# A change to a kernel

A Trainium2 kernel in raw Bass. Each change is traced through the code before it is run; then its result is given, and at the end why.

## The inputs

The reference program's inputs, by name, type and shape:

~~~text
x: float32 [8, 256, 128]
ctx_512: float32 [8, 1601, 64]
L0_xattn_Wk: float32 [128, 128]
L0_xattn_bk: float32 [128]
L0_xattn_Wq: float32 [128, 128]
L0_xattn_bq: float32 [128]
L0_xattn_Wv: float32 [128, 128]
L0_xattn_bv: float32 [128]
L0_xattn_Wck: float32 [64, 128]
L0_xattn_bck: float32 [128]
L0_xattn_Wcq: float32 [128, 128]
L0_xattn_bcq: float32 [128]
L0_xattn_Wcv: float32 [64, 128]
L0_xattn_bcv: float32 [128]
L0_xattn_Wp: float32 [128, 128]
L0_xattn_bp: float32 [128]
L0_ffn_kernel: float32 [128, 128]
L0_ffn_bias: float32 [128]
L0_ffn_a: float32 [128, 16]
L0_ffn_b: float32 [16, 128]
L1_xattn_ln1_g: float32 [128]
L1_xattn_ln1_b: float32 [128]
L1_xattn_ln2_g: float32 [128]
L1_xattn_ln2_b: float32 [128]
L1_xattn_a1_wq: float32 [16, 128, 32]
L1_xattn_a1_wk: float32 [16, 128, 32]
L1_xattn_a1_wv: float32 [16, 128, 32]
L1_xattn_a1_li1_w: float32 [512, 128]
L1_xattn_a1_li1_b: float32 [128]
L1_xattn_a1_lnx_g: float32 [128]
L1_xattn_a1_lnx_b: float32 [128]
L1_xattn_a1_lny_g: float32 [128]
L1_xattn_a1_lny_b: float32 [128]
L1_xattn_a1_ln3_g: float32 [128]
L1_xattn_a1_ln3_b: float32 [128]
L1_xattn_a1_li2_w: float32 [128, 512]
L1_xattn_a1_li2_b: float32 [512]
L1_xattn_a1_li3_w: float32 [512, 128]
L1_xattn_a1_li3_b: float32 [128]
L1_xattn_a2_wq: float32 [16, 128, 32]
L1_xattn_a2_wk: float32 [16, 64, 32]
L1_xattn_a2_wv: float32 [16, 64, 32]
L1_xattn_a2_li1_w: float32 [512, 128]
L1_xattn_a2_li1_b: float32 [128]
L1_xattn_a2_lnx_g: float32 [128]
L1_xattn_a2_lnx_b: float32 [128]
L1_xattn_a2_lny_g: float32 [64]
L1_xattn_a2_lny_b: float32 [64]
L1_xattn_a2_ln3_g: float32 [128]
L1_xattn_a2_ln3_b: float32 [128]
L1_xattn_a2_li2_w: float32 [128, 512]
L1_xattn_a2_li2_b: float32 [512]
L1_xattn_a2_li3_w: float32 [512, 128]
L1_xattn_a2_li3_b: float32 [128]
L1_ffn_W1: float32 [512, 128]
L1_ffn_b1: float32 [512]
L1_ffn_W2: float32 [128, 512]
L1_ffn_b2: float32 [128]
L2_xattn_Wq: float32 [128, 128]
L2_xattn_bq: float32 [128]
L2_xattn_Wk: float32 [64, 128]
L2_xattn_bk: float32 [128]
L2_xattn_Wv: float32 [64, 128]
L2_xattn_bv: float32 [128]
L2_ffn_w_shared_in: float32 [128, 256]
L2_ffn_w_shared_out: float32 [128, 128]
L2_ffn_w1_shared: float32 [128, 256]
L2_ffn_w2: float32 [8, 128, 128]
L2_ffn_w_gate: float32 [128, 8]
L2_ffn_gate_bias: float32 [8]
L3_xattn_Wq: float32 [128, 128]
L3_xattn_Wkv: float32 [256, 64]
L3_xattn_Wo: float32 [128, 128]
L3_ffn_w_gate: float32 [352, 128]
L3_ffn_w_up: float32 [352, 128]
L3_ffn_w_down: float32 [128, 352]
~~~

## The kernel

This version passes the check below. Parts that the changes do not touch are left out, as marked.

~~~python
from contextlib import ExitStack
import numpy as np
import concourse.bass as bass
from concourse import mybir
F32 = mybir.dt.float32
BF16 = mybir.dt.bfloat16
I32 = mybir.dt.int32
ALU = mybir.AluOpType
ACT = mybir.ActivationFunctionType
AX_X = mybir.AxisListType.X
RMAX = bass.bass_isa.ReduceOp.max
RADD = bass.bass_isa.ReduceOp.add
P = 128
B = 8
S = 256
QT = S // P
# ... lines 17 to 20 left out
LC = 1601
KT = -(-LC // P)
LCP = KT * P
# ... lines 24 to 31 left out
        self.ctx = ctx
        self.made = 0
        sb = self.sb
        self.x = sb("x_res", [P, NT, C])
        self.ps = ctx.enter_context(nc.psum_tensor("ps", [P, 8, BANK], F32))
        self.ident = sb("ident", [P, P])
# ... lines 38 to 44 left out
    def sb(self, name, shape, dt=F32, ctx=None):
        self.made += 1
        return (ctx or self.ctx).enter_context(self.nc.sbuf_tensor(f"{name}_{self.made}", shape, dt))
def sems(nc, ctx, *names, start=0):
    made = [ctx.enter_context(nc.semaphore(n)) for n in names]
    if start:
        for s in made:
            nc.gpsimd.sem_inc(s, start)
    def clear_all():
        nums = sorted(s.num for s in made)
        while nums:
            n = 1
            while n < len(nums) and nums[n] == nums[0] + n:
                n += 1
            nc.gpsimd.sem_clear(range(nums[0], nums[0] + n))
            nums = nums[n:]
    ctx.callback(clear_all)
    return made
# ... lines 63 to 108 left out
def normalized(nc, k, src, xn, outs, loads=(), src_dram=None, keys=None, project=False):
    with ExitStack() as ctx:
        stats_done, aggr_done, var_ready, rstd_ready, normed, turned, taken, loaded = sems(
# ... lines 112 to 179 left out
def project_ffn(nc, k, y, wp, bp, wf, bf, xn, xt):
    order = [("y", 0), ("y", 1), ("y", 2), ("n", 0), ("y", 3), ("n", 1), ("n", 2), ("n", 3)]
    nth = {step: i for i, step in enumerate(order)}
    with ExitStack() as ctx:
        turned, taken, summed, added = sems(nc, ctx, "turned", "taken", "summed", "added")
# ... lines 185 to 188 left out
        def _(pe):
            for i, (kind, c) in enumerate(order):
                src, w, bias = (y, wp, bp) if kind == "y" else (xn, wf, bf)
                bank = k.ps[:, 2 + i % 3, :]
# ... lines 193 to 243 left out
def norms(nc, k, src, twice, g_row, b_row, gb, x1, xn, outs, loads=()):
    factor, eps = (1.0 + EPS, EPS * EPS) if twice else (1.0, EPS)
    with ExitStack() as ctx:
        spread, copied, turned, taken, scaled, shifted, loaded = sems(nc, ctx, "spread", "copied", "turned", "taken",
# ... lines 248 to 325 left out
def mlp(nc, k, src, gb, w2, b2, w3, b3, func, xn, xt, big, out, add, sums=(), ternary=()):
    with ExitStack() as ctx:
        turned, taken, hid_full, hid_done, summed, added = sems(nc, ctx, "turned", "taken", "hid_full", "hid_done",
# ... lines 329 to 338 left out
        plan = [("turn", 0), ("turn", 1), ("up", 0), ("turn", 2), ("up", 1), ("down", 0), ("turn", 3), ("up", 2),
                ("down", 1), ("up", 3), ("down", 2), ("down", 3)]
        @block.tensor
        def _(pe):
            for kind, c in plan:
# ... lines 344 to 364 left out
                else:
                    bank = k.ps[:, 6 + c % 2, :]
# ... lines 367 to 428 left out
def transpose(nc, k, src, c, dsts):
    with ExitStack() as ctx:
        turned, taken = sems(nc, ctx, "turned", "taken")
        block = ctx.enter_context(nc.Block())
        @block.tensor
        def _(pe):
            for q in range(NT // 4):
                for i in range(4):
                    ins = pe.transpose(k.ps[0:c, q, P * i:P * i + P], src(4 * q + i), k.ident[:])
                ins.then_inc(turned, 1)
        @block.scalar
        def _(act):
            for q in range(NT // 4):
                act.wait_ge(turned, q + 1)
                for dst, g, b in dsts:
                    out = dst[0:c, BANK * q:BANK * q + BANK]
                    if g is None:
                        act.activation(out, k.ps[0:c, q, :], ACT.Copy).then_inc(taken, 1)
                    else:
                        act.activation(out, k.ps[0:c, q, :], ACT.Identity, scale=g, bias=b).then_inc(taken, 1)
def linear_tokens(nc, k, n, terms, bias, out, add=None):
    per = min(NT, BANK // n)
    groups = NT // per
    with ExitStack() as ctx:
# ... lines 453 to 455 left out
        def _(pe):
            for g in range(groups):
                bank = k.ps[:, g, 0:n * per]
# ... lines 459 to 501 left out
def heads_plan():
# ... lines 503 to 507 left out
    plan = []
    for r in range(-2, SG // 3 + 3):
        for kind, ahead, i in period:
# ... lines 511 to 519 left out
    slot, ring = {}, {}
    for step in plan:
        if step[0] in ("project", "scores"):
            slot[step] = len(slot)
        elif step[0] in ("max", "neg", "out"):
            ring[step] = len(ring)
    return plan, slot, ring
def self_heads(nc, k, causal, scale, xq, xk, wq, wk, wv, qb, kb, vb, w1, b1, x, xo, loads=()):
    plan, slot, ring = heads_plan()
    with ExitStack() as ctx:
        def sb(name, shape, dt=F32):
            return k.sb(name, shape, dt, ctx)
# ... lines 532 to 536 left out
        ot = sb("ot", [P, 2, 4, S])
        rden = sb("rden", [P, S])
# ... lines 539 to 544 left out
        s_full, s_free, ring_full, ring_free, pv_done, summed, divided, o_free, kept, cut, half = sems(
# ... lines 546 to 551 left out
        def wait(eng, sem, count):
            if count > 0:
                eng.wait_ge(sem, count)
        def wait_filled(eng, step):
            eng.wait_ge(s_full, slot[step] + 1)
        def wait_drained(eng, step):
            eng.wait_ge(s_free, slot[step] + 1)
        def wait_ring(eng, step):
            eng.wait_ge(ring_full, ring[step] + 1)
        def wait_consumed(eng, step):
            eng.wait_ge(ring_free, ring[step] + 1)
# ... lines 563 to 735 left out
        def _(pool):
# ... lines 737 to 751 left out
            for kind, n in plan:
                if kind == "max":
                    while done < SG and (4 * done + 3) // 3 == n:
# ... lines 755 to 759 left out
                        neg = mx[:, at:at + 4, :].rearrange("p j q -> p q j")
# ... lines 761 to 780 left out
def cross_attention(nc, k, split, nh, d, scale, ctx_t, q_in, wq, wk, wv, y, ctx_tokens=None):
# ... lines 782 to 787 left out
    no = nh // og
# ... lines 789 to 808 left out
    turns = lambda g: [("q_turn", g)] + ([("k_turn", g, 0), ("k_turn", g, 1)] if split else [])
# ... lines 810 to 858 left out
    use = {s: n for n, s in enumerate(ring_steps)}
# ... lines 860 to 866 left out
    with ExitStack() as ctx:
        def sb(name, shape, dt=F32):
            return k.sb(name, shape, dt, ctx)
# ... lines 870 to 872 left out
        ot = sb("ot", [P, ow])
        if apart:
            acc, ones_col = sb("prob_sums", [P, 2, 4 * S]), sb("ones_col", [P, 1])
        rden = sb("rden", [P, QT, og])
# ... lines 877 to 893 left out
        a_in, b_in, cleared, set_up, q_in_place, parts, ring_full, free0, free1 = sems(
# ... lines 895 to 902 left out
        def ring(step, dt=F32):
            bank = k.ps[:, use[step] % 2, :]
            return bank if dt == F32 else bank.bitcast(dt)
        def wait_ring_reuse(pe, b, step):
            u = use[step]
            pe.wait_ge(ring_free[u % 2], START + b * (per // 2) + u // 2)
        def wait_consumed(eng, b, step):
            u = use[step]
            eng.wait_ge(ring_free[u % 2], START + b * (per // 2) + u // 2 + 1)
# ... lines 912 to 917 left out
        def pair(u):
# ... lines 919 to 958 left out
        def _(pool):
# ... lines 960 to 974 left out
            def emit(i0, steps):
                for off, step in steps:
# ... lines 977 to 989 left out
                    elif kind == "place_max":
# ... lines 991 to 993 left out
                        neg = negm[:, g, :].rearrange("p (q h) -> p q h", q=QT)
# ... lines 995 to 1017 left out
        def _(pe):
            def emit(i0, steps):
                for off, step in steps:
# ... lines 1021 to 1119 left out
                    elif kind == "weigh":
                        a, _, squares = group(g)
                        if g == 0 and nv:
                            pe.wait_ge(s_free, START + nsu * b + nv)
                        if g % gps == 0:
                            pe.wait_ge(o_free, START + no * b + a + 1)
                        pe.wait_ge(s_free, START + nsu * b + nv + g + 1)
# ... lines 1127 to 1131 left out
                        ins.then_inc(pv_done, 1)
# ... lines 1133 to 1149 left out
        def _(act):
            def emit(i0, steps):
                for off, step in steps:
# ... lines 1153 to 1157 left out
                    if kind == "keys":
# ... lines 1159 to 1161 left out
                        act.activation(kf[:, 4 * g:4 * g + n, :], ring(step)[:, 0:C * n].rearrange(
                            "p (t c) -> p t c", c=C), ACT.Copy).then_inc(free, 1)
                    elif kind == "queries":
                        qt, n = quses[g]
                        if common:
                            act.activation(qtok[:, qt, 0, :], ring(step)[:, 0:R], ACT.Copy).then_inc(free, 1)
                        else:
                            act.activation(qtok[:, qt, n // CC:n // CC + BANK // CC, 0:CC],
                                           ring(step).rearrange("p (h c) -> p h c", c=CC),
                                           ACT.Copy).then_inc(free, 1)
                    elif kind == "q_turn" and not split:
                        act.activation(qhh_t[:, g % 2, :], ring(step, BF16)[:, 0:hb * S],
                                       ACT.Copy).then_inc(q_half, 1)
                        act.activation(qlo_t[0:CC, g % 2, :], ring(step, BF16)[0:CC, hb * S:2 * hb * S],
                                       ACT.Copy).then_inc(free, 1)
                    elif kind == "k_turn":
                        lo, hi = 8 * P * step[2], min(8 * P * step[2] + 8 * P, LC)
                        act.activation(kt[:, g, lo:hi], ring(step, BF16)[:, 0:hi - lo], ACT.Copy).then_inc(free, 1)
                    elif kind == "max_turn" and not split:
                        act.activation(q2[0:R, g, :], ring(step)[0:R, 0:hb * S], ACT.Copy).then_inc(free, 1)
                    elif kind == "values":
                        act.wait_ge(s_full, START + nsu * b + g + 1)
# ... lines 1184 to 1191 left out
                        act.activation(dst, src, ACT.Copy).then_inc(s_free, 1)
                    elif kind == "scores":
                        u = nv + g
                        act.wait_ge(s_full, START + nsu * b + u + 1)
                        act.wait_ge(pv_done, START + ns * b + max(g - 1, 0))
# ... lines 1197 to 1201 left out
                        act.activation(pr[0:m, g % 2, 0:n], pair(u)[0:m, 0:n], ACT.Exp,
                                       scale=scale).then_inc(s_free, 1)
# ... lines 1204 to 1206 left out
        def _(dve):
            def emit(i0, steps):
                for off, step in steps:
# ... lines 1210 to 1270 left out
                    elif kind == "weigh" and apart:
                        a, tiles, _ = group(g)
                        m = min(P, LC - P * tiles[-1])
                        dve.wait_ge(s_free, START + nsu * b + nv + g + 1)
# ... lines 1275 to 1280 left out
                    elif kind == "take":
                        if apart:
                            dve.wait_ge(summed, START + no * b + g + 1)
                        else:
                            dve.wait_ge(pv_done, START + ns * b + gps * (g + 1))
                        dve.wait_ge(y_full, START + no * b + g)
                        dve.tensor_copy(ot[:], obank).then_inc(o_free, 1)
                    elif kind == "turn":
                        dve.wait_ge(y_full, START + no * b + g + 1)
                        yb = ybank[:, 0:S].rearrange("p (q j n) -> p q j n", q=QT, j=og)
                        if apart:
                            sums = ybank[:, S:2 * S].rearrange("p (q j n) -> p q j n", q=QT, j=og)[:, :, :, 0]
                        else:
                            sums = yb[:, :, :, d]
                        dve.reciprocal(rden[:], sums).then_inc(rden_ready, 1)
                        dve.wait_ge(rden_ready, START + no * b + g + 1)
                        for qt in range(QT):
                            o = y[:, bass.ds(QT * b + qt, 1), d * og * g:d * og * (g + 1)]
                            dve.tensor_tensor(
                                o.rearrange("p t (j n) -> p (t j) n", n=d), yb[:, qt, :, 0:d],
                                rden[:, qt, :].rearrange("p (j n) -> p j n", n=1).broadcast_to([P, og, d]),
                                ALU.mult).then_inc(y_half if qt == 0 else y_free, 1)
# ... lines 1303 to 1310 left out
KPIECE = (0, 1, 0, 1, 2, 0)
QPIECE = (0, 0, 1, 1, 0, 2)
PROWS = 8 * PIECES
SROWS = PROWS + 2
GH = 8
GT = 4
# ... lines 1317 to 1323 stand in the diff
        sb = lambda name, shape, dt=F32: k.sb(name, shape, dt, ctx)
        self.ctx_s = sb("ctx_s", [P, 2, LC])
        self.kf = sb("kf", [P, LC])
        self.kp = [sb(f"k{i}", [P, LC], BF16) for i in range(3)]
        self.kt0 = sb("kt0", [P, GH, LC], BF16)
        self.qp = [sb(f"q{i}", [P, TOK], BF16) for i in range(3)]
# ... lines 1330 to 1336 left out
class FirstKeys:
    def __init__(self, nc, ctx, tiles, wk, ctx_dram, wk_dram):
        self.tiles, self.wk = tiles, wk
        self.loads = [(wk, wk_dram), (tiles.ctx_s[0:CC, 0, :], ctx_dram)]
        self.ctx_in, self.ones_set, self.filled, self.drained, self.cut, self.sent = sems(
# ... lines 1342 to 1354 left out
    def drain(self, act, k):
        for c, (lo, hi) in enumerate(CHUNKS):
            act.wait_ge(self.filled, c + 1)
            act.activation(self.tiles.kf[:, lo:hi], k.ps[:, 4 + c, 0:hi - lo], ACT.Copy).then_inc(self.drained, 1)
# ... lines 1359 to 1373 left out
def first_queries(nc, k, keys, tiles, xt, wcq, bcq, y, w, at, b):
    rounder = 1.5 * 2.0 ** 23
    qf = y.rearrange("p t c -> p (t c)")
    with ExitStack() as ctx:
        m, mt, s, r = (k.sb(n, shape, F32, ctx) for n, shape in (("qm", [P, 1]), ("qmt", [1, 1]), ("qs", [P, 1]),
                                                                 ("qr", [P, 1])))
        turned, spread, lora, dve_step, filled, drained, cut = sems(nc, ctx, "turned", "spread", "lora", "dve_step",
# ... lines 1381 to 1383 left out
        def _(pe):
# ... lines 1385 to 1388 left out
            pe.transpose(k.ps[0:1, 0, 0:P], m[:], k.ident[:]).then_inc(turned, 1)
# ... lines 1390 to 1397 left out
        def _(dve):
# ... lines 1399 to 1402 left out
            dve.tensor_scalar(s[:], k.ps[:, 2, 0:1], 1.0 / 7.0, 0.0, ALU.mult, ALU.add).then_inc(dve_step, 1)
            dve.wait_ge(dve_step, 3)
            dve.reciprocal(r[:], s[:]).then_inc(dve_step, 1)
            dve.wait_ge(dve_step, 4)
            dve.tensor_scalar(w, w, r[:], rounder, ALU.mult, ALU.add).then_inc(dve_step, 1)
# ... lines 1408 to 1410 left out
            dve.tensor_scalar(w, w, -8.0, s[:], ALU.max, ALU.mult).then_inc(dve_step, 1)
# ... lines 1412 to 1426 left out
def split_plan(ready):
    slots, steps = [], [(-89.0, ("ones",)), (-90.0 if ready else -69.7, ("ctx", 1))]
    if not ready:
        slots += [(-80.0, ("qproj", 0))] + [(-71.0 + c, ("qproj", c)) for c in range(1, 4)]
        steps += [(-69.9, ("qsplit", 0)), (-69.8, ("qsend", 0)), (3, ("qsplit", 1))]
        steps += [(36 + 2.9 * i, ("qsend", 1, i)) for i in range(2 * PIECES)]
    for b in range(B):
        at = PER * (b - 1)
        if b >= 2:
            steps.append((at - 34, ("ctx", b)))
        if b >= 1:
            first, apart = (at - 9.5, 1.5) if b == 1 else (at - 22.5, 1)
            slots += [(first + apart * c, ("kproj", b, c)) for c in range(4)]
            steps += [(first + 5.5 + 2.4 * i, ("ksplit", b, i)) for i in range(4)]
            for a in range(GT):
                steps += [(first + 15.5 + 8 * a + 0.65 * i, ("ksend", b, a, i)) for i in range(2 * PIECES)]
        first, apart = (-19.5, 2) if b == 0 else (at + 9.5, 1)
        slots += [(first + apart * s, ("vproj", b, s)) for s in range(5)]
    for n in range(NG):
        lo = KT * (n - 1) - LEAD
# ... lines 1447 to 1452 stand in the diff
    for i, (_, step) in enumerate(slots):
        work += LENGTH[step[0]]
        done.append([work])
        if i >= 2 and slots[i - 2][1][0] == "scores":
            work += LENGTH["weigh"]
        done[i].append(work)
    points = [(i, half) for i in range(len(slots)) for half in range(2)]
    items = {point: [] for point in points}
    for n in range(NG):
        lo = KT * (n - 1) - LEAD
        begin, end = [next(i for i in range(len(slots)) if i + 1 == len(slots) or slots[i + 1][0] - 1 > t)
                      for t in (lo, lo + KT)]
        mine = [point for point in points if begin <= point[0] < end]
        low, high = done[begin - 1][1] if begin else 0.0, done[end - 1][1]
# ... lines 1467 to 1493 stand in the diff
            if skip:
                skip = False
                continue
# ... lines 1497 to 1503 stand in the diff
def split_cross(nc, k, scale, tiles, ctx_t, xt, wq, wk, wv, y):
    plan, slot, ring = split_plan(wq is None)
    maxes = {}
    for s in plan:
        if s[0] == "max":
            maxes.setdefault(s[1], []).append(s)
    with ExitStack() as ctx:
        def sb(name, shape, dt=F32):
            return k.sb(name, shape, dt, ctx)
        ctx_s, kf, kp, qp, qs = tiles.ctx_s, tiles.kf, tiles.kp, tiles.qp, tiles.qs
        kt = (tiles.kt0, sb("kt1", [P, GH, LC], BF16))
        qf = y.rearrange("p t c -> p (t c)")
# ... lines 1516 to 1528 stand in the diff
        kt_in = [sems(nc, ctx, *[f"kt_in{u}_{a}" for a in range(GT)]) for u in range(2)]
        ring_free, q_cut = (free_pair, free_one), (q_cut0, q_cut1)
        ctx_in, q_in, neg_in = (ctx_in0, ctx_in1), (q_in0, q_in1), (neg_in0, neg_in1)
        QPART = (slice(0, BANK), slice(BANK, TOK))
        def wait(eng, sem, count):
            if count > 0:
                eng.wait_ge(sem, count)
        def spair(step):
            return k.ps[:, 2 * (slot[step] % 2):2 * (slot[step] % 2) + 2, :]
        def wait_filled(eng, step):
            eng.wait_ge(s_full, slot[step] + 1)
        def wait_drained(eng, step):
            eng.wait_ge(s_free, slot[step] + 1)
        def bank(step, i=0):
            return k.ps[:, 4 + i if ring[step] % 2 == 0 else 6, :]
        def freed(step):
            return ring_free[ring[step] % 2]
        def wait_ring_reuse(pe, step):
            wait(pe, freed(step), ring[step] // 2)
        def wait_ring(eng, step):
            eng.wait_ge(ring_full, ring[step] + 1)
        def wait_consumed(eng, *steps):
            for f in range(2):
                of = [ring[s] for s in steps if ring[s] % 2 == f]
                if of:
                    eng.wait_ge(ring_free[f], max(of) // 2 + 1)
        def item(n, i):
            qt, gg, c, j = i // 16, i // 8 % 2, i // 2 % 4, i % 2
            return j, 2 * (n % GT) + gg, S * (n // GT) + P * qt, min(CH * c, LC - CH)
# ... lines 1558 to 1568 left out
        def _(sp):
            for step in plan:
                kind = step[0]
                if kind == "ctx":
                    b = step[1]
                    if b >= 2:
                        wait_filled(sp, ("vproj", b - 2, 4))
# ... lines 1576 to 1589 left out
                elif kind == "ksend":
                    b, a, i = step[1], step[2], step[3]
                    p, j = sorted(range(PIECES), key=lambda p: KPIECE[p])[i // 2], i % 2
                    if b >= 2 and i == 0:
                        wait_filled(sp, ("scores", PER * (b - 2) + KT * a + KT - 1))
# ... lines 1595 to 1598 left out
                elif kind == "negsend":
                    n = step[1]
                    wait_drained(sp, ("neg", n))
                    for j in range(2):
                        sp.dma_start(qs[CC * j + PROWS:CC * j + SROWS, 2 * (n % GT):2 * (n % GT) + 2,
                                        S * (n // GT):S * (n // GT) + S],
                                     sg[4 * j:4 * j + 4, n % 2, :]).then_inc(neg_in[n % 2], 16)
        @block.tensor
        def _(pe):
            for step in plan:
                kind = step[0]
                if kind == "fill":
                    kind, of = step[1], step[1:]
                    pair = spair(of)
                    wait(pe, s_free, slot[of] - 1)
                    if kind == "qproj":
                        c = of[1]
                        pe.matmul(pair[:, 0, :], wq, xt[:, BANK * c:BANK * c + BANK], start=True,
                                  stop=True).then_inc(s_full, 1)
                    elif kind == "kproj":
                        b, c = of[1], of[2]
# ... lines 1620 to 1623 left out
                        pe.matmul(pair[:, 0, 0:hi - lo], wk[0:R, :], ctx_s[0:R, b % 2, lo:hi], start=True,
                                  stop=True).then_inc(s_full, 1)
                    elif kind == "vproj":
                        b, s = of[1], of[2]
                        for i, t in enumerate(range(3 * s, min(3 * s + 3, KT))):
                            m = min(P, LC - P * t)
                            ins = pe.matmul(pair[0:m, 0, H * 9 * i:H * 9 * i + H * 9],
                                            ctx_s[0:R, b % 2, P * t:P * t + m], wv[0:R, :], start=True, stop=True)
                        ins.then_inc(s_full, 1)
                    elif kind == "neg":
                        n = of[1]
                        pe.wait_ge(cut, 2 * n + 2)
                        for qt in range(QT):
# ... lines 1637 to 1642 stand in the diff
                        b, a = n // GT, n % GT
                        m = min(P, LC - P * t)
                        if u == 0:
                            pe.wait_ge(ones_in, 16 * 4)
                        if t == 0:
                            pe.wait_ge(neg_in[n % 2], 32 * (n // 2) + 32)
                        for jj in range(4):
                            j, g = jj % 2, 2 * a + jj // 2
                            rows = slice(CC * j, CC * j + SROWS)
                            ins = pe.matmul(pair[0:m, j, S * (jj // 2):S * (jj // 2) + S],
                                            kt[b % 2][rows, g, P * t:P * t + m], qs[rows, g, S * b:S * b + S],
                                            start=True, stop=True)
                        ins.then_inc(s_full, 1)
                elif kind == "max":
                    n, i0, count = step[1], step[2], step[3]
                    b, a = n // GT, n % GT
                    if i0 == 0:
                        wait(pe, kt_in[b % 2][a], KT_IN * (b // 2) + KT_IN * (b % 2))
                        if wq is not None:
                            pe.wait_ge(q_in[0 if b < 2 else 1], 16 * 2 * PIECES)
                    wait_ring_reuse(pe, step)
                    for i in range(count):
                        j, g, tok, lo = item(n, i0 + i)
                        rows = slice(CC * j, CC * j + PROWS)
                        ins = pe.matmul(bank(step, i)[:, 0:CH], qs[rows, g, tok:tok + P],
                                        kt[b % 2][rows, g, lo:lo + CH], start=True, stop=True)
                    ins.then_inc(ring_full, 1)
                elif kind == "weigh":
                    u = step[1]
                    n, t = u // KT, u % KT
                    b, a = n // GT, n % GT
                    m = min(P, LC - P * t)
                    if t == 0:
                        if a == 0:
                            wait_drained(pe, ("vproj", b, 4))
                        if n == 0:
                            pe.wait_ge(o_clear, 1)
                        wait(pe, taken, n)
                    wait_drained(pe, ("scores", u))
                    for jj in range(4):
                        j, h = jj % 2, 4 * a + jj
                        at = 2 * S * j + S * (jj // 2)
# ... lines 1685 to 1697 stand in the diff
                kind = step[0]
                if kind == "drain":
                    kind, of = step[1], step[1:]
                    pair = spair(of)
                    if kind == "qproj":
                        o = qf[:, BANK * of[1]:BANK * of[1] + BANK]
                        wait_filled(act, of)
                        act.activation(o, pair[:, 0, :], ACT.Copy).then_inc(s_free, 1)
                    elif kind == "kproj":
                        b, c = of[1], of[2]
                        lo, hi = CHUNKS[c]
                        wait(act, k_cut, 4 * b - 4)
                        wait_filled(act, of)
                        act.activation(kf[:, lo:hi], pair[:, 0, 0:hi - lo], ACT.Copy).then_inc(s_free, 1)
                    elif kind == "vproj":
                        b, s = of[1], of[2]
                        tiles = range(3 * s, min(3 * s + 3, KT))
                        n, m = len(tiles), min(P, LC - P * tiles[-1])
                        wait(act, pv_done, PER * (b - 1))
                        wait_filled(act, of)
                        act.activation(v[0:m, b % 2, 3 * s:3 * s + n, :].rearrange("p t c -> p (t c)"),
                                       pair[0:m, 0, 0:H * 9 * n], ACT.Copy).then_inc(s_free, 1)
                    elif kind == "neg":
                        n = of[1]
                        wait(act, neg_in[n % 2], 32 * (n // 2))
# ... lines 1723 to 1728 stand in the diff
                        wait(act, pv_done, u - 2)
                        wait_filled(act, of)
                        act.activation(pr[0:m, u % 3, :], pair[0:m].rearrange("p a n -> p (a n)"), ACT.Exp,
                                       scale=scale).then_inc(s_free, 1)
                elif kind == "qsend" and step[1] == 0:
                    send_queries(act, 0, (1,))
# ... lines 1735 to 1741 stand in the diff
            o, done = QPART[part], q_cut[part]
            wait_drained(eng, ("qproj", 0 if part == 0 else 3))
            eng.tensor_copy(qp[0][:, o], qf[:, o]).then_inc(done, 1)
            eng.wait_ge(done, 1)
            eng.tensor_tensor(qf[:, o], qf[:, o], qp[0][:, o], ALU.subtract).then_inc(done, 1)
# ... lines 1747 to 1750 left out
        def split_keys(eng, b, i):
            if i == 0:
                wait_drained(eng, ("kproj", b, 3))
                for a in range(GT):
                    wait(eng, kt_in[(b - 1) % 2][a], KT_IN * ((b - 1) // 2) + KT_IN * ((b - 1) % 2))
# ... lines 1756 to 1767 left out
        def _(dve):
            dve.memset(obank, 0.0).then_inc(o_clear, 1)
            for step in plan:
# ... lines 1771 to 1773 left out
                elif kind == "max":
                    n, i0, count = step[1], step[2], step[3]
                    wait(dve, placed, n - 1)
# ... lines 1777 to 1779 left out
                    else:
                        src = bank(step)[:, 0:CH].rearrange("p (a n) -> p a n", a=1)
                    dve.tensor_reduce(mx[:, n % 2, i0:i0 + count], src, AX_X, ALU.max).then_inc(freed(step), 1)
                elif kind == "place":
                    n = step[1]
                    wait_consumed(dve, *maxes[n])
                    wait(dve, cut, 2 * (n - 1))
# ... lines 1787 to 1807 stand in the diff
            pool.memset(kp[2][0:2 * GH, :], 1.0).then_inc(ones_set, 1)
            for step in plan:
                kind = step[0]
                if kind == "qsplit" and step[1] == 1:
                    split_queries(pool, 1)
                elif kind == "ksplit":
                    split_keys(pool, step[1], step[2])
                elif kind == "cut":
                    n = step[1]
                    pool.wait_ge(placed, n + 1)
                    if n >= 2:
                        wait_filled(pool, ("neg", n - 2))
                    neg = negm[:, n % 2, :].rearrange("p (q g j) -> p q j g", q=QT, g=2)
                    out = pc[:, n % 2, :, :].rearrange("p q (j e g) -> p q j e g", j=2, e=2)
# ... lines 1822 to 1827 stand in the diff
def wide_plan():
    period = [("scores", 0, 0), ("max", 1, 2), ("sums", -1), ("qproj", 2), ("take", -1), ("max", 1, 3), ("scores", 0, 1),
              ("weigh", 0, 0), ("max", 1, 4), ("scores", 0, 2), ("weigh", 0, 1), ("max", 1, 5), ("scores", 0, 3),
              ("max", 1, 6), ("weigh", 0, 2), ("scores", 0, 4), ("out", -1), ("weigh", 0, 3), ("max", 1, 7),
              ("scores", 0, 5), ("max", 1, 8), ("weigh", 0, 4), ("scores", 0, 6), ("max", 1, 9), ("kproj", 2),
              ("max", 1, 10), ("weigh", 0, 5), ("max", 2, 0), ("vproj", 1), ("neg", 1), ("weigh", 0, 6), ("max", 2, 1)]
    plan = []
    for n in range(-3, NG + 1):
        for kind, ahead, *part in period:
            g = n + ahead
            if not 0 <= g < NG:
                continue
            if kind == "qproj":
                if g % GT == 0:
                    plan.append((kind, g // GT))
            elif kind == "out":
                if g % GT == GT - 1:
                    plan.append((kind, g // GT))
            else:
                plan.append((kind, g, *part))
    slot, ring = {}, {}
    for step in plan:
        if step[0] in ("scores", "kproj", "vproj", "qproj"):
            slot[step] = len(slot)
        elif step[0] in ("max", "neg", "out"):
            ring[step] = len(ring)
    return plan, slot, ring
def wide_cross(nc, k, scale, ctx_t, xt, wq, wk, wv, w1, b1, x, xo):
    plan, slot, ring = wide_plan()
    with ExitStack() as ctx:
        def sb(name, shape, dt=F32):
            return k.sb(name, shape, dt, ctx)
# ... lines 1860 to 1862 left out
        qt = sb("qt", [P, 2, GT, S])
        pr = sb("probs", [P, NPR, 4, 2, S])
        acc = sb("sums", [P, 2, 4, 2, S])
        ot = sb("ot", [P, 2, GT, S])
        rden = sb("rden", [P, S])
# ... lines 1868 to 1871 left out
        s_full, s_free, ring_full, ring_free, pv_done, added, summed, divided, o_free = sems(
            nc, ctx, "s_full", "s_free", "ring_full", "ring_free", "pv_done", "added", "summed", "divided", "o_free")
        set_up, ctx_in0, ctx_in1, placed, cut = sems(nc, ctx, "set_up", "ctx_in0", "ctx_in1", "placed", "cut")
# ... lines 1875 to 1877 left out
        def wait(eng, sem, count):
            if count > 0:
                eng.wait_ge(sem, count)
        def wait_filled(eng, step):
            eng.wait_ge(s_full, slot[step] + 1)
        def wait_drained(eng, step):
            eng.wait_ge(s_free, slot[step] + 1)
        def wait_ring(eng, step):
            eng.wait_ge(ring_full, ring[step] + 1)
        def wait_consumed(eng, step):
            eng.wait_ge(ring_free, ring[step] + 1)
# ... lines 1889 to 1897 left out
        def _(sp):
            for b in range(B):
                if b >= 2:
                    wait_filled(sp, ("kproj", GT * (b - 2) + GT - 1))
                    wait_filled(sp, ("vproj", GT * (b - 2) + GT - 1))
# ... lines 1903 to 1905 left out
        def _(pe):
            for step in plan:
                kind = step[0]
                if kind == "qproj":
                    b = step[1]
                    wait(pe, s_free, slot[step])
                    for a in range(GT):
                        ins = pe.matmul(sbanks[:, a, 0:S], wq[:, P * a:P * a + P], xt[:, S * b:S * b + S], start=True,
                                        stop=True)
                    ins.then_inc(s_full, 1)
                elif kind == "vproj":
                    n = step[1]
                    b, a = n // GT, n % GT
                    wait(pe, s_free, slot[step])
# ... lines 1920 to 1926 left out
                    ins.then_inc(s_full, 1)
                elif kind == "scores":
                    n, w = step[1], step[2]
                    b, a = n // GT, n % GT
                    wait(pe, s_free, slot[step])
                    if w == 0:
                        wait_consumed(pe, ("neg", n))
                    last = tiles(w)[-1][0]
# ... lines 1935 to 1943 left out
                    ins.then_inc(s_full, 1)
                elif kind == "kproj":
# ... lines 1946 to 1948 left out
                    wait(pe, s_free, slot[step])
# ... lines 1950 to 1953 left out
                    ins.then_inc(s_full, 1)
                elif kind == "max":
                    n, i0 = step[1], step[2]
                    b, a = n // GT, n % GT
                    if i0 == 0:
                        wait_drained(pe, ("kproj", n))
                        wait_drained(pe, ("qproj", b))
                    wait(pe, ring_free, ring[step])
# ... lines 1962 to 1965 left out
                    ins.then_inc(ring_full, 1)
                elif kind == "neg":
# ... lines 1968 to 1971 left out
                    wait(pe, ring_free, ring[step])
# ... lines 1973 to 1975 left out
                    ins.then_inc(ring_full, 1)
                elif kind == "weigh":
                    n, w = step[1], step[2]
                    if w == 0:
                        wait_drained(pe, ("vproj", n))
                        wait(pe, o_free, n)
                    wait_drained(pe, ("scores", n, w))
# ... lines 1983 to 1986 left out
                    ins.then_inc(pv_done, 1)
                elif kind == "sums":
# ... lines 1989 to 1993 left out
                    for w in range(NADD, NW):
                        wait_drained(pe, ("scores", n, w))
# ... lines 1996 to 2000 left out
                elif kind == "out":
                    b = step[1]
                    pe.wait_ge(o_free, GT * b + GT)
                    wait(pe, ring_free, ring[step])
# ... lines 2005 to 2009 left out
                    ins.then_inc(ring_full, 1)
        @block.scalar
        def _(act):
            for step in plan:
                kind = step[0]
                if kind == "qproj":
                    b = step[1]
                    if b >= 2:
                        wait_filled(act, ("scores", GT * (b - 2) + GT - 1, NW - 1))
                    wait_filled(act, step)
                    act.activation(qt[:, b % 2, :, :], sbanks[:, :, 0:S], ACT.Copy).then_inc(s_free, 1)
                elif kind == "vproj":
                    n = step[1]
                    wait(act, pv_done, NW * (n - 1))
# ... lines 2024 to 2096 left out
        def _(pool):
# ... lines 2098 to 2101 left out
            for step in plan:
# ... lines 2103 to 2113 left out
                elif kind == "max" and step[2] == 10:
# ... lines 2115 to 2118 left out
                    neg = negm[:, n % 2, :].rearrange("p (q j) -> p q j", j=4)
# ... lines 2120 to 2135 left out
I = 352
# ... lines 2137 to 2166 left out
def finish(nc, k, y, wo, wall, xn, xt, out):
    plan = [("y", 0), ("wo", 0), ("y", 1), ("wo", 1), ("w", 0), ("n", 0), ("gu", 0), ("y", 2), ("wo", 2), ("n", 1),
            ("gu", 1), ("y", 3), ("wo", 3), ("h", 0), ("down", 0), ("n", 2), ("gu", 2), ("h", 1), ("down", 1), ("n", 3),
            ("gu", 3), ("h", 2), ("down", 2), ("h", 3), ("down", 3)]
    turns = [(kind, c, j) for kind, c in plan if kind in ("y", "n", "h") for j in range(3 if kind == "h" else 1)]
    turn = {t: i for i, t in enumerate(turns)}
# ... lines 2173 to 2176 left out
    with ExitStack() as ctx:
        sb = lambda name, shape: k.sb(name, shape, F32, ctx)
# ... lines 2179 to 2183 left out
        turned, taken, weights_turned, weights_in, wo_done, added, gu_done, silu_done, up_done, gated = sems(
            nc, ctx, "turned", "taken", "weights_turned", "weights_in", "wo_done", "added", "gu_done", "silu_done",
            "up_done", "gated")
        step, scaled, down_done, final, stored = sems(nc, ctx, "step", "scaled", "down_done", "final", "stored")
# ... lines 2188 to 2259 left out
        def _(act):
            for kind, c in plan:
# ... lines 2262 to 2268 left out
                elif kind == "w":
# ... lines 2270 to 2274 left out
                    last = I - 2 * P
# ... lines 2276 to 2284 left out
        def _(dve):
# ... lines 2286 to 2303 left out
            def last(c):
# ... lines 2305 to 2379 left out
def normalize_context(nc, k, ctx_tokens, g_col, b_col, out_t):
    NB = 3
    with ExitStack() as ctx:
        sb = lambda name, shape, n: [k.sb(f"{name}{u}", shape, F32, ctx) for u in range(n)]
# ... lines 2384 to 2386 left out
        padded, stats_done, aggr_done, var_ready, rstd_ready, centered, normed, turned, taken = sems(
# ... lines 2388 to 2390 left out
        last = LC - LCP + P
# ... lines 2392 to 2467 left out
        sb = lambda name, shape: k.sb(name, shape, F32, ctx)
# ... lines 2469 to 2541 left out
    return dict(out=lambda ts: k.x[:, ts, :], add=lambda ts: k.x[:, ts, :])
# ... lines 2543 to 2547 left out
        sb = lambda name, shape, dt=F32: k.sb(name, shape, dt, c0)
# ... lines 2549 to 2578 left out
        sb = lambda name, shape, dt=F32: k.sb(name, shape, dt, c0)
# ... lines 2580 to 2626 left out
        sb = lambda name, shape, dt=F32: k.sb(name, shape, dt, c0)
        xt, qt, yc = sb("xt", [P, TOK]), sb("qt", [P, TOK]), sb("yc", [P, NT, CC])
# ... lines 2629 to 2638 left out
        sb = lambda name, shape, dt=F32: k.sb(name, shape, dt, c0)
# ... lines 2640 to 2657 left out
        sb = lambda name, shape, dt=F32: k.sb(name, shape, dt, c0)
# ... lines 2659 to 2691 left out
def spaced(w, d, width, fill=0.0):
# ... lines 2693 to 2746 left out
~~~

## The check

Each version is built for the chip and then run in the instruction-level simulator with its race detector on. The run must end, and the outputs must be finite and agree with the reference within bounds. A version can fail by a data race, a semaphore race, a deadlock, NaN or inf, wrong values, a read of memory that it has not written, or a refusal by the build. The simulator fills memory that was never written with NaN and refuses most reads of bytes that still belong to an earlier tile.

## Change 1, to the kernel above

~~~diff
--- before.py
+++ after.py
@@ -1317,7 +1317,7 @@
 NG = B * GT
 PER = KT * GT
 LEAD = 8
-LENGTH = dict(scores=0.25, weigh=0.6, qproj=0.9, kproj=0.9, vproj=1.0, neg=0.25)
+LENGTH = dict(scores=0.25, weigh=0.6, qproj=0.9, kproj=0.9, vproj=1.0, neg=0.25, turn=0.4)
 KT_IN = 16 * 2 * PIECES
 class SplitTiles:
     def __init__(self, k, ctx):
@@ -1447,6 +1447,8 @@
         hi = lo + KT
         steps += [(hi, ("place", n)), (hi + 0.1, ("cut", n)), (hi + 4.6, ("negsend", n))]
         slots.append((hi + 4.5, ("neg", n)))
+        if n < NG - 1:
+            slots.append((KT * n + 15.5, ("turn", n)))
     slots = sorted(slots + [(u, ("scores", u)) for u in range(NG * KT)], key=lambda e: e[0])
     steps.sort(key=lambda e: e[0])
     done, work = [], 0.0
@@ -1467,27 +1469,29 @@
         for item in range(32):
             at = low + (high - low) * (item + 0.5) / 32
             items[next(point for point in mine if done[point[0]][point[1]] >= at)].append(("max", n, item))
-    plan, turns = [], []
+    plan = []
     for i, (_, step) in enumerate(slots):
+        last = None
         until = slots[i + 1][0] - 1 if i + 1 < len(slots) else 1e9
         plan.append(("fill",) + step)
         while steps and steps[0][0] < until:
             plan.append(steps.pop(0)[1])
-        plan += items[i, 0] + turns
-        turns = []
+        plan += items[i, 0]
         if i >= 2 and slots[i - 2][1][0] == "scores":
             u = slots[i - 2][1][1]
             plan.append(("weigh", u))
             if u % KT == KT - 1:
-                turns = [("turn", u // KT)]
+                last = u // KT
         plan += items[i, 1]
         if i:
             plan.append(("drain",) + slots[i - 1][1])
-        if turns:
-            plan.append(("take", turns[0][1]))
+        if last is not None:
+            plan.append(("take", last))
     last = NG * KT - 1
-    plan += [("weigh", last - 1), ("drain", "scores", last), ("weigh", last), ("take", NG - 1), ("turn", NG - 1)]
+    plan += [("weigh", last - 1), ("drain", "scores", last), ("weigh", last), ("take", NG - 1),
+             ("fill", "turn", NG - 1), ("drain", "turn", NG - 1)]
     slot = {step: i for i, (_, step) in enumerate(slots)}
+    slot["turn", NG - 1] = len(slots)
     out, ring, skip = [], {}, False
     for step in plan:
         if step[0] == "max":
@@ -1497,7 +1501,7 @@
             wide = len(ring) % 2 == 0 and step[2] < 31
             step = step + (2 if wide else 1,)
             skip = wide
-        if step[0] in ("max", "turn"):
+        if step[0] == "max":
             ring[step] = len(ring)
         out.append(step)
     return out, slot, ring
@@ -1516,13 +1520,13 @@
         v = sb("v_cur", [P, 2, KT, H * 9])
         pr = sb("probs", [P, 3, 4 * S])
         ot = sb("ot", [P, S])
-        rden = sb("rden", [P, QT, 4])
+        raw = sb("raw", [P, 2, QT, 4, 9])
         mx, negm = sb("mx", [P, 2, 32]), sb("negm", [P, 2, 8])
         pc = sb("max_pieces", [P, 2, QT, 8], BF16)
         sg = sb("max_rows", [8, 2, S], BF16)
-        ring_full, free_pair, free_one, s_full, s_free, pv_done, taken, rden_ready, y_half, placed, cut = sems(
-            nc, ctx, "ring_full", "free_pair", "free_one", "s_full", "s_free", "pv_done", "taken", "rden_ready",
-            "y_half", "placed", "cut")
+        ring_full, free_pair, free_one, s_full, s_free, pv_done, taken, divided, placed, cut = sems(
+            nc, ctx, "ring_full", "free_pair", "free_one", "s_full", "s_free", "pv_done", "taken", "divided",
+            "placed", "cut")
         ones_set, ones_in, o_clear, ctx_in0, ctx_in1, q_cut0, q_cut1, q_in0, q_in1, k_cut, neg_in0, neg_in1 = sems(
             nc, ctx, "ones_set", "ones_in", "o_clear", "ctx_in0", "ctx_in1", "q_cut0", "q_cut1", "q_in0", "q_in1",
             "k_cut", "neg_in0", "neg_in1")
@@ -1637,6 +1641,11 @@
                             ins = pe.transpose(pair[:, 0, :].bitcast(BF16)[0:8, P * qt:P * qt + P],
                                                pc[:, n % 2, qt, :], k.identb[:])
                         ins.then_inc(s_full, 1)
+                    elif kind == "turn":
+                        pe.wait_ge(taken, of[1] + 1)
+                        for i in range(QT):
+                            ins = pe.transpose(pair[:, 0, P * i:P * i + P], ot[:, P * i:P * i + P], k.ident[:])
+                        ins.then_inc(s_full, 1)
                     else:
                         u = of[1]
                         n, t = u // KT, u % KT
@@ -1685,13 +1694,6 @@
                         ins = pe.matmul(obank[32 * jj:32 * jj + 9, :], v[0:m, b % 2, t, 9 * h:9 * h + 9],
                                         pr[0:m, u % 3, at:at + S], start=(t == 0), stop=(t == KT - 1))
                     ins.then_inc(pv_done, 1)
-                elif kind == "turn":
-                    n = step[1]
-                    pe.wait_ge(taken, n + 1)
-                    wait_ring_reuse(pe, step)
-                    for i in range(QT):
-                        ins = pe.transpose(bank(step)[:, P * i:P * i + P], ot[:, P * i:P * i + P], k.ident[:])
-                    ins.then_inc(ring_full, 1)
         @block.scalar
         def _(act):
             for step in plan:
@@ -1723,6 +1725,13 @@
                         wait_filled(act, of)
                         act.activation(sg[:, n % 2, :], pair[:, 0, :].bitcast(BF16)[0:8, 0:S],
                                        ACT.Copy).then_inc(s_free, 1)
+                    elif kind == "turn":
+                        n = of[1]
+                        wait(act, divided, n - 1)
+                        wait_filled(act, of)
+                        act.activation(raw[:, n % 2, :, :, :],
+                                       pair[:, 0, 0:S].rearrange("p (q j n) -> p q j n", q=QT, j=4)[:, :, :, 0:9],
+                                       ACT.Copy).then_inc(s_free, 1)
                     else:
                         u = of[1]
                         m = min(P, LC - P * (u % KT))
@@ -1735,7 +1744,7 @@
                 elif kind == "take":
                     n = step[1]
                     if n >= 1:
-                        wait_ring(act, ("turn", n - 1))
+                        wait_filled(act, ("turn", n - 1))
                     act.wait_ge(pv_done, KT * (n + 1))
                     act.activation(ot[:], obank, ACT.Copy).then_inc(taken, 1)
         def split_queries(eng, part):
@@ -1787,21 +1796,6 @@
                     dve.tensor_reduce(negm[:, n % 2, :].rearrange("p (q j) -> p q j", j=2),
                                       mx[:, n % 2, :].rearrange("p (q c j) -> p q j c", c=4, j=2), AX_X, ALU.max,
                                       negate=True).then_inc(placed, 1)
-                elif kind == "turn":
-                    n = step[1]
-                    b, a = n // GT, n % GT
-                    wait_ring(dve, step)
-                    yb = bank(step)[:, 0:S].rearrange("p (q j n) -> p q j n", q=QT, j=4)
-                    if n >= 1:
-                        dve.wait_ge(y_half, n)
-                        wait_consumed(dve, ("turn", n - 1))
-                    dve.reciprocal(rden[:], yb[:, :, :, 8]).then_inc(rden_ready, 1)
-                    dve.wait_ge(rden_ready, n + 1)
-                    for qt in range(QT):
-                        o = y[:, QT * b + qt, 32 * a:32 * a + 32].rearrange("p (j n) -> p j n", n=8)
-                        r = rden[:, qt, :].rearrange("p (j n) -> p j n", n=1).broadcast_to([P, 4, 8])
-                        dve.tensor_tensor(o, yb[:, qt, :, 0:8], r,
-                                          ALU.mult).then_inc(y_half if qt == 0 else freed(step), 1)
         @block.gpsimd
         def _(pool):
             pool.memset(ctx_s[CC:R, 1, :], 1.0).then_inc(ones_set, 1)
@@ -1822,6 +1816,15 @@
                     pool.tensor_copy(out[:, :, :, 0, :], neg).then_inc(cut, 1)
                     pool.wait_ge(cut, 2 * n + 1)
                     pool.tensor_tensor(out[:, :, :, 1, :], neg, out[:, :, :, 0, :], ALU.subtract).then_inc(cut, 1)
+                elif step[0:2] == ("drain", "turn"):
+                    n = step[2]
+                    b, a = n // GT, n % GT
+                    wait_drained(pool, step[1:])
+                    for qt in range(QT):
+                        o = y[:, QT * b + qt, 32 * a:32 * a + 32].rearrange("p (j n) -> p j n", n=8)
+                        ins = pool.tensor_tensor(o, raw[:, n % 2, qt, :, 0:8],
+                                                 raw[:, n % 2, qt, :, 8:9].broadcast_to([P, 4, 8]), ALU.divide)
+                    ins.then_inc(divided, 1)
 NW = 7
 NADD = 5
 NPR = 4
~~~

### Trace

1. The hunks in order.
   - `LENGTH` gains `turn=0.4`.
   - `split_plan` adds slots `("turn", n)` at `KT * n + 15.5` for n < 31. The carried `turns` list becomes a local `last`, and the tail adds a fill and a drain of turn 31 with `slot["turn", NG - 1] = len(slots)`. `ring` now holds only max steps.
   - `rden` goes and `raw` [P, 2, 2, 4, 9] F32 comes; `rden_ready` and `y_half` go and `divided` comes.
   - PE gets a fill branch `turn`, into bank 0 of a score pair, counted by `s_full`; its ring branch goes.
   - ACT gets a drain branch `turn` into `raw`, counted by `s_free`; `take` waits with `wait_filled`.
   - The DVE turn block goes; Pool gets a divide into `y`, counted by `divided`.

2. Constants: LC = 1601 gives KT = 13; B = 8 and GT = 4 give NG = 32 (this agrees with 32-row groups of four heads over 128 channels), so PER = 52 and there are 416 scores slots. `raw` adds 576 bytes per partition and `rden` released 32. The growth is 544 bytes and the full total cannot be formed from the printed lines.

3. Does the fill of turn n come after its take in the plan? For n = 0, scores 12 is at some index i; weigh 12 is emitted in iteration i+2, with `("take", last)` at its end. Turn 0 is at 15.5, after scores 13, 14 and 15, so at index i+4 or later. For n = 15, scores 207 is weighed two slots on, while the turn is at 210.5, after scores 208, 209 and 210. For n = 30 the turn is at 405.5, after scores 403 to 405, while scores 402 is what closes item 30. In every case the take comes first.

4. Does the tail still fit? It assumes that the last two slots are scores 414 and 415. The latest others are neg 31 at 13*31 - 8 + 4.5 = 399.5 and turn 30 at 405.5, so it does. With L = len(slots), the loop drains up to slot L-2; the tail then emits weigh 414, drain 415, weigh 415, take 31, fill turn 31 and drain turn 31. Turn 31 has slot L, so `wait(pe, s_free, slot[of] - 1)` asks for L-1 drains, which covers slot L-2, the last user of pair L % 2. Scores 415 is in the other pair.

5. Pair reuse in the middle. Every slot gives one `s_full` and one `s_free`; the ACT turn branch gives exactly one `.then_inc(s_free, 1)`, as the others do, and only ACT increments it. Slots are filled and drained in list order, so the count still means "slots up to here". A turn at slot s overwrites bank 2*(s%2) after slot s-2 was drained. The next user, s+2, waits for s+1 drains, the turn's among them. No PE write and ACT read meet in one bank.

6. PE turn: `pe.wait_ge(taken, of[1] + 1)` precedes two transposes of `ot` halves into columns 0:128 and 128:256 of one 2 KiB bank. The second may clear written bits over the bank, but the Trainium skill's PSUM page says that clears bits, not data, and nothing accumulates here. Later scores, neg and projection matmuls there start afresh (`start=True` on those printed). The increment sits on the second transpose; the TensorE page says matmuls complete in program order, so both halves have landed.

7. `ot` reuse: take n waits `wait_filled(act, ("turn", n - 1))`. Turn n-1 is at 13n + 2.5 and take n falls after scores 13n+14 is filled, so the awaited fill is earlier in the plan. `obank` reuse still has `wait(pe, taken, n)` before the first weigh of item n.

8. Shapes on ACT: `pair[:, 0, 0:S]` becomes q=2, j=4, n=32, cut to 0:9, against `raw[:, n % 2]` of [P, 2, 4, 9]. That is partition plus three free dims, equal on both sides. The transposed column 32*j + r holds row r of head j, which `obank[32 * jj:32 * jj + 9, :]` wrote; r = 8 was the denominator in the removed `yb[:, :, :, 8]`. All nine values come across.

9. `raw` reuse: drain turn n waits `divided >= n - 1`. Turn 2 waits for 1, the division of turn 0, which used `raw[:, 0]`; turn 31 waits for 30, covering turn 29. Does one increment on the second of two Pool instructions cover the first? The skill's GPSIMD page gives each core its 16 partitions of each instruction, taken in turn, and completion of the second needs all eight cores. The page's warning concerns reads of partitions written by another core; here both instructions keep their own partitions and neither reads the other's output. The old DVE code also relied on the second multiply's `freed` to release a bank the first had read. Closed.

10. Pool's read: `wait_drained(pool, step[1:])` with step `("drain", "turn", n)` looks up `("turn", n)`, present for all n including 31. The read of `raw` follows ACT's completion. Both inputs and the output are SBUF, so Pool touches no PSUM. Shapes: o [P, 4, 8], numerator [P, 4, 8], denominator [P, 4, 1] broadcast to [P, 4, 8]. Is `ALU.divide` accepted on Pool? The Trainium skill does not list Pool's ALU operations; this stays an open risk, with no printed line against it.

11. `y` is also `qf`. Could Pool write `y` before a query split reads it? Part 0 is split on DVE at -69.9; b = 0 and 1 write columns 0 to 511 of `qf`, that part. The scores depend on max values, which wait for `q_in` and so for the cut pieces; Pool also waits `placed` in cut 0, which DVE issues after its split. Part 1 is split by Pool at time 3, and writes to columns 512 on start at b = 2, whose max steps wait `q_in[1]`. Scores, drain and turn follow from there. Different turns write disjoint 32-column blocks, and the two `qt` writes are different token tiles.

12. Ring: only max steps remain, numbered anew, so parity still alternates banks 4-5 and 6. Each reduce increments `freed(step)` once, so `ring[step] // 2` counts the earlier users of that parity exactly. Wide pairing depends on `len(ring) % 2` and `step[2] < 31`, so a pair cannot cross items. `wait_consumed(dve, *maxes[n])` uses the same new tuples. The removed DVE waits guarded only `rden` and the ring read, both gone.

13. Deadlock: PE waits ACT's take, ACT waits Pool's `divided` of two turns before, Pool waits ACT's drain at its own plan position. Each awaited event stands earlier in the one plan all engines walk. Pool's new wait could delay ksplit and thereby kproj's `k_cut` wait, but ksplit's prerequisites and turn drains are likewise earlier. `LENGTH[step[0]]` finds `turn`, and place n still falls at `end`, after all points below it.

14. End of scope: turn 31 is divided after the last drain, and `divided` is among the cleared semaphores, its clear issued on Pool after the block. The left-out lines that close the block are not guessed at.

15. Nothing followed to a failure. The riskiest new access is ACT's overwrite of `raw[:, n % 2]`, closed by `wait(act, divided, n - 1)`; next is Pool's write into `y`, closed by `wait_drained(pool, step[1:])` and the query chain. The remaining doubt is the legality of a Pool divide. The forecast is a pass.

Verdict before the run: it passes the check (chance of passing: 82 in 100).

### Result

The version was refused by the build.

~~~text
AssertionError: tensor_tensor on nc.gpsimd: divide with in0 dt.float32, in1 dt.float32 and out dt.float32 has no Pool-engine datapath: with a floating-point out the Pool engine runs only pow, or add, subtract and mult on floating-point inputs (neuron-cc: NCC_IBIR766 "the Pool engine only supports pow/add/subtract/mult for float TensorTensor", or NCC_IXCG966 / NCC_IXCG083 when in0 is a 32- or 64-bit integer); use nc.vector.tensor_tensor
  line 2684, in network: layer0(nc, k, a, xn, tokens(a["x"]))
  line 2574, in layer0: split_cross(nc, k, float(1.0 / np.sqrt(8)), tiles, a["ctx_t"], xt, None, wck[:], wcv[:], y2[:])
  line 1799, in split_cross: @block.gpsimd
  line 1825, in _: ins = pool.tensor_tensor(o, raw[:, n % 2, qt, :, 0:8],
~~~

## Trying a fix

The build refuses a Pool `tensor_tensor` whose op is divide: with a floating-point output Pool runs only pow, add, subtract and mult. Line 1825 is the new `ins = pool.tensor_tensor(o, raw[:, n % 2, qt, :, 0:8],` that ends in `ALU.divide`; `raw` has the default dtype F32. The change put it there in place of the DVE reciprocal and multiply. Step 10 left its legality open. A repair has to supply the inverse denominators from another engine, ordered between ACT's drain and Pool's read. One small DVE `reciprocal` on column 8 of `raw`, counted by a new semaphore, does that, and Pool keeps both products as `ALU.mult`. Moving the whole division to DVE, as the reciprocal and multiply that stood there before, would also be legal, but would give back the work that the change moved. No other printed line asks Pool for a divide.

~~~diff
--- before.py
+++ after.py
@@ -1525,7 +1525,7 @@
         pc = sb("max_pieces", [P, 2, QT, 8], BF16)
         sg = sb("max_rows", [8, 2, S], BF16)
-        ring_full, free_pair, free_one, s_full, s_free, pv_done, taken, divided, placed, cut = sems(
-            nc, ctx, "ring_full", "free_pair", "free_one", "s_full", "s_free", "pv_done", "taken", "divided",
-            "placed", "cut")
+        ring_full, free_pair, free_one, s_full, s_free, pv_done, taken, inverted, divided, placed, cut = sems(
+            nc, ctx, "ring_full", "free_pair", "free_one", "s_full", "s_free", "pv_done", "taken", "inverted",
+            "divided", "placed", "cut")
         ones_set, ones_in, o_clear, ctx_in0, ctx_in1, q_cut0, q_cut1, q_in0, q_in1, k_cut, neg_in0, neg_in1 = sems(
             nc, ctx, "ones_set", "ones_in", "o_clear", "ctx_in0", "ctx_in1", "q_cut0", "q_cut1", "q_in0", "q_in1",
@@ -1797,4 +1797,8 @@
                                       mx[:, n % 2, :].rearrange("p (q c j) -> p q j c", c=4, j=2), AX_X, ALU.max,
                                       negate=True).then_inc(placed, 1)
+                elif step[0:2] == ("drain", "turn"):
+                    n = step[2]
+                    wait_drained(dve, step[1:])
+                    dve.reciprocal(raw[:, n % 2, :, :, 8], raw[:, n % 2, :, :, 8]).then_inc(inverted, 1)
         @block.gpsimd
         def _(pool):
@@ -1820,9 +1824,9 @@
                     n = step[2]
                     b, a = n // GT, n % GT
-                    wait_drained(pool, step[1:])
+                    pool.wait_ge(inverted, n + 1)
                     for qt in range(QT):
                         o = y[:, QT * b + qt, 32 * a:32 * a + 32].rearrange("p (j n) -> p j n", n=8)
                         ins = pool.tensor_tensor(o, raw[:, n % 2, qt, :, 0:8],
-                                                 raw[:, n % 2, qt, :, 8:9].broadcast_to([P, 4, 8]), ALU.divide)
+                                                 raw[:, n % 2, qt, :, 8:9].broadcast_to([P, 4, 8]), ALU.mult)
                     ins.then_inc(divided, 1)
 NW = 7
~~~

Pool now issues only a permitted float mult. DVE reads `raw` after ACT's drain, and Pool waits for `inverted` n + 1, so both the inverses and ACT's numerators have landed. ACT's reuse wait on `divided` follows both. The extra DVE wait looks back along the same plan, so no cycle arises. One semaphore is added and no SBUF. Left-out DVE branches, the SBUF total and a fault hidden behind the refusal remain; a pass is likely. Chance of passing: 86 in 100.

The patched version passed the check.

The pass confirms that Pool's float multiply is accepted and that the waits on `inverted` satisfy the check; the patched version was not run on a chip. The patch cures the fault for the check, and gives up having DVE free of this step. "A repair has to supply the inverse denominators from another engine" is too strong: the message lists pow for Pool. No hunk was tested alone.

## Why change 1 failed

The deciding rule comes from the build's message: an operation that has no datapath on Pool for a floating-point output is refused, whatever the shapes, memories or waits are. The assertion fires while `split_cross` traces its gpsimd block, so the check never reaches a race or a deadlock. Before the change, `dve.reciprocal` and the multiply after it both stood on DVE, and no printed Pool instruction divided.

On a chip. The build refuses this version, so no program exists and nothing reaches a chip.

The trace in hindsight. Step 10 stopped short. It asked "Is `ALU.divide` accepted on Pool?" and left the point open; step 15 named it the remaining doubt and still forecast a pass at 82. Memory and shapes were checked, the operation was not settled. The rule itself had to be known, but the diff pointed to the place: it removes a reciprocal and `ALU.mult` on DVE and puts in a floating-point divide on Pool, while the printed Pool `tensor_tensor` in the cut branch uses only `ALU.subtract`.

Step 7 is slightly off when it says that take n falls after scores 13n+14 is filled. For n = 0, 4, and so on to 24, a `vproj` slot stands at 13n + 12.5, between scores 13n+12 and 13n+13, so take n comes after the fill of scores 13n+13 only. For n = 31 neither slot exists, and the take stands in the tail. Turn n-1 at 13n + 2.5 is still earlier, so its conclusion holds.

The refusal came before the simulation, so the first run tested none of the trace's ordering steps. The patched version passed with the slots, the ring numbering and the wait on `divided` as the change had them, which agrees with steps 3 to 9 and 12 in their conclusions.

To carry over. When elementwise work moves from DVE to Pool, check the ALU operation against what Pool runs for that dtype as well as operand memory and shape; by the message, a floating-point `tensor_tensor` there may be pow, add, subtract or mult, and divide is refused.
